# A change to a kernel

A Trainium2 kernel in raw Bass. Each change is traced through the code before it is run; then its result is given, and at the end why.

## The inputs

From the reference program:

~~~python
kernel_name = 'mk_xattn_ffn_d2_seqx_r8_b9f777'
~~~

The reference program's inputs, by name, type and shape:

~~~text
x: float32 [4, 256, 128]
ctx_1024: float32 [4, 256, 128]
L0_xattn_w_cq: float32 [128]
L0_xattn_b_cq: float32 []
L0_xattn_w_c: float32 [128]
L0_xattn_b_c: float32 []
L0_xattn_w_q: float32 [128]
L0_xattn_b_q: float32 []
L0_xattn_W_l: float32 [128, 512]
L0_xattn_b_l: float32 [128]
L0_ffn_Wg: float32 [128, 8]
L0_ffn_W1: float32 [8, 128, 256]
L0_ffn_W2: float32 [8, 128, 256]
L0_ffn_W3: float32 [8, 256, 128]
L1_xattn_W_q: float32 [128, 128]
L1_xattn_W_k: float32 [128, 128]
L1_xattn_W_v: float32 [128, 128]
L1_xattn_W_o: float32 [128, 128]
L1_xattn_b_o: float32 [128]
L1_ffn_kernel: bfloat16 [128, 128]
L1_ffn_input_scale: float32 [1]
L1_ffn_kernel_scale: float32 [1]
L1_ffn_bias: bfloat16 [128]
~~~

## The kernel

This version passes the check below. Parts that the changes do not touch are left out, as marked.

~~~python
import concourse.bass as bass
from concourse import mybir
from contextlib import ExitStack
P = 128
BATCH, SEQ = 4, 256
TOK = BATCH * SEQ
NT = TOK // P
TPB = SEQ // P
HALF = TOK // 2
TPH = NT // 2
E, HID = 8, 256
HB = HID // P
HALVES = ((0, TPH), (TPH, NT))
CHUNKS = ((0, TPH), (TPH, NT - TPB), (NT - TPB, NT))
UNITS = 2 * E
HEADS, HD = 16, 8
HPG = 4
G = HEADS // HPG
QUAD = 32
SHIFT_ROW = 24
WARM_UP = 4
EPS = 1e-5
ATT_SCALE = HD ** -0.5
C_AQ, C_AK, C_ONE, C_IOTA, C_ID = 0, 1, 2, 3, 3 + E
C_ZERO = C_IOTA
N_CONST = C_ID + P
S_WCQ, S_WQ, S_B, S_SIN, S_SK, N_SMALL = 0, 1, 2, 5, 6, 7
def build(nc, x_d, ctx_d, ctxT_d, small_d, wc_d, const_d, wl_d, bl_d, wg_d, w12_d, w3_d,
# ... lines 29 to 32 left out
    ALU = mybir.AluOpType
    ACT = mybir.ActivationFunctionType
    AX = mybir.AxisListType
    stack = ExitStack()
    with stack:
        def sb(name, shape, dt=fp32):
            return stack.enter_context(nc.sbuf_tensor(name, shape, dt))
        def sem(name):
            return stack.enter_context(nc.semaphore(name))
        def plain(ap):
            return ap.bitcast(fp32)
# ... lines 44 to 52 left out
        raw = sb("raw", [P, E * 2 * HID + E * HB * P])
# ... lines 54 to 62 left out
        fb = sb("fb", [P, P], bf16)
        xs = sb("xs", [P, NT, P])
# ... lines 65 to 108 left out
        qs, qa = (keyed[:, (G * HPG + G * n) * SEQ:(G * HPG + G * (n + 1)) * SEQ]
                  .rearrange("p (g q) -> p g q", g=G) for n in range(2))
        N_PROBS = HPG * TPB * SEQ
        probs = raw[:, 0:2 * N_PROBS].rearrange("p (u h k q) -> p u h k q", u=2, h=HPG, k=TPB)
        rest = sb("rest", [P, (4 + G) * SEQ])
        ks = rest[:, 0:2 * SEQ].rearrange("p (u k) -> p u k", u=2)
        hiQ = rest[:, 2 * SEQ:3 * SEQ]
# ... lines 116 to 123 left out
        f16, xq = (cpT[:, n * HALF:(n + 1) * HALF].bitcast(bf16) for n in range(2))
        xqT, fovf = ctxT[:, 0:HALF].bitcast(bf16), ctxT[:, HALF:TOK].bitcast(fp16)
        vflat = vall[:, :, :].rearrange("p t d -> p (t d)")
        yb, yz = (vflat[:, n * HALF:(n + 1) * HALF].bitcast(bf16) for n in range(2))
        fv = ccT
        fe = attT[:, 0:2, :, :].rearrange("p a b c -> p (a b c)")
        fq = attT[:, 2:4, :, :].rearrange("p a b c -> p (a b c)")
# ... lines 131 to 133 left out
        res = cT[:, :].rearrange("p (t d) -> p t d", t=NT)
        lone = {i: stack.enter_context(nc.psum_tensor(f"bank{i}", [P, 512], fp32)) for i in (0, 1, 2, 7)}
        pair = [stack.enter_context(nc.psum_tensor(f"banks{i}{i + 1}", [P, 1024], fp32)) for i in (3, 5)]
# ... lines 137 to 141 left out
        names = """
# ... lines 143 to 147 left out
          route_s uv_ps silu_s hid_s
           y_ps y_w x3T_ps x3T_hi x3T_lo proj_ps q_hi k_hi qs_s ks_s km_act bo_added
          km_pool s1_ps s1_max mT_ps qa_s s2_ps p_s v_s pv_ps o_ev oT_ps den_s ao_s aoT_ps aoT_ev wo_ps x3_s
          rs_s kv_s kovf_s fv_s q_s ovf_s f_s r_s r_pool q_pool nmr_s yz_pool out_pool xq_s fT_ps fT_ev f_ps y_s
          yz_s out_s""".split()
        S = {n: sem(n) for n in names}
        block = stack.enter_context(nc.Block())
        @block.sync
        def _(sp):
            for h in range(2):
                tiles = slice(*HALVES[h])
                sp.dma_start(xs[:, tiles, :], x_d[:, tiles, :]).then_inc(S[f"ld_x{h}"], 16)
            sp.dma_start(ctxT[:, :], ctxT_d).then_inc(S["ld_ctx"], 16)
            sp.dma_start(ctx[:, :, :], ctx_d).then_inc(S["ld_ctx"], 16)
            sp.dma_start(wl[:, :, :], wl_d).then_inc(S["ld_wl"], 16)
            sp.wait_ge(S["ld_x1"], 16)
            sp.wait_ge(S["ld_const"], 16)
            sp.dma_start(w12raw, w12_d).then_inc(S["ld_w12"], 16)
            sp.wait_ge(S["ld_ctx"], 32)
            sp.dma_start(w3raw, w3_d).then_inc(S["ld_w3"], 16)
            sp.wait_ge(S["setup"], 1)
            sp.wait_ge(S["ld_w12"], 16)
            blank = negm[:, :, :, :].rearrange("p u t c -> p (u t c)").unsqueeze(1).broadcast_to([P, 2 * G, HALF])
            sp.dma_start(plain(keyed[:, 0:G * HPG * SEQ]).rearrange("p (n c) -> p n c", n=2 * G), blank)\
                .then_inc(S["km_zero"], 16)
            for c, span in enumerate(CHUNKS):
                if c == 1:
                    sp.wait_ge(S["out_pool"], 1)
                else:
                    sp.wait_ge(S["out_s"], c // 2 + 1)
                sp.dma_start(out_d[:, slice(*span), :], res[:, slice(*span), :]).then_inc(S["stored"], 16)
            sp.wait_ge(S["stored"], 16 * len(CHUNKS))
        @block.gpsimd
        def _(pool):
# ... lines 182 to 185 left out
            pool.memset(vones[:, :, :, HD:HD + 1], 1.0).then_inc(S["setup"], 1)
            def inverse_deviation(n, part, span):
                tiles = slice(*span)
                pool.wait_ge(S["mean_s"], NT * (n - 1) + span[1])
                pool.tensor_scalar(vpe[:, tiles], mv[:, tiles, 1], EPS, None, ALU.add).then_inc(S["var_s"], 1)
                pool.wait_ge(S["var_s"], 2 * (n - 1) + part + 1)
                pool.tensor_tensor(rstd[:, tiles], vpe[:, tiles], expo[:, tiles], ALU.pow).then_inc(S["rstd_s"], 1)
                pool.wait_ge(S["rstd_s"], 2 * (n - 1) + part + 1)
# ... lines 194 to 240 left out
            def masked_keys(m, g, first):
                pool.wait_ge(S["ks_s"], m + 1)
                if not first:
                    pool.wait_ge(S["s2_ps"], 2 * (m - 3))
                for j in range(2, HPG):
                    rows = slice(QUAD * j, QUAD * (j + 1))
                    pool.tensor_tensor(km[rows, g, j, :], ks[rows, g % 2, :],
                                       const[rows, C_ZERO:C_ZERO + 1].broadcast_to([QUAD, SEQ]), ALU.add)\
                        .then_inc(S["km_pool"], 1)
                    pool.wait_ge(S["km_pool"], 2 * m + j - 1)
# ... lines 251 to 278 left out
            cols = slice(0, CHUNKS[0][1] * P)
            pool.wait_ge(S["f_s"], 4)
            pool.tensor_tensor(fq[:, cols], fv[:, cols], fe[:, cols], ALU.add).then_inc(S["r_pool"], 1)
            inverse_deviation(4, 2, CHUNKS[2])
            pool.wait_ge(S["r_pool"], 1)
            pool.tensor_tensor(fq[:, cols], fq[:, cols], fe[:, cols], ALU.subtract).then_inc(S["q_pool"], 1)
            cols, tiles, n = slice(CHUNKS[1][0] * P, CHUNKS[1][1] * P), slice(*CHUNKS[1]), CHUNKS[1][1] - CHUNKS[1][0]
            pool.wait_ge(S["y_s"], 2)
            pool.tensor_tensor(yz[:, cols].rearrange("p (t d) -> p t d", t=n),
                               yb[:, cols].rearrange("p (t d) -> p t d", t=n),
                               fb[:, :].unsqueeze(1).broadcast_to([P, n, P]), ALU.add).then_inc(S["yz_pool"], 1)
            pool.wait_ge(S["yz_pool"], 1)
            pool.tensor_tensor(res[:, tiles, :], xs[:, tiles, :], yz[:, cols].rearrange("p (t d) -> p t d", t=n),
                               ALU.add).then_inc(S["out_pool"], 1)
        @block.scalar
        def _(act):
            act.dma_start(const[:, :], const_d).then_inc(S["ld_const"], 16)
# ... lines 296 to 313 left out
            def w12_hi(*experts):
                act.wait_ge(S["ld_w12"], 16)
                for e in experts:
                    act.copy(w12[:, e, 0, :], w12raw[:, e, :]).then_inc(S["w12_hi"], 1)
            def turned(b):
                act.wait_ge(S["aT_ps"], b + 1)
                act.copy(attT[:, b, :, :], bk[2 + b][:, :]).then_inc(S["aT_ev2"], 1)
            def query_context(h):
                act.wait_ge(S["c2q_ps"], h + 1)
                act.copy(c2qT[:, h * HALF:(h + 1) * HALF], bk[h][:, :]).then_inc(S["c2q_ev"], 1)
# ... lines 324 to 358 left out
            def values_out(h):
                act.wait_ge(S["v_ps"], h + 1)
                act.copy(vall[:, h * TPH:(h + 1) * TPH, :], bk[6 + h][:, :]).then_inc(S["v_ev"], 1)
            def normed_hi(h):
                act.wait_ge(S["xT_ps"], h + 1)
                act.copy(xT[:, 0, h * HALF:(h + 1) * HALF], bk[4 + h][:, :]).then_inc(S["xT_hi"], 1)
# ... lines 365 to 375 left out
            def third_scaled(t):
                act.wait_ge(S["mr3"], t // TPH + 1)
                act.activation(xn[:, t, :], xs[:, t, :], ACT.Identity, scale=rstd[:, t:t + 1],
                               bias=nmr[:, t:t + 1]).then_inc(S["ln3"], 1)
            def logits_out(h):
                act.wait_ge(S["logitT_ps"], h + 1)
                act.copy(logitT[:, h * HALF:(h + 1) * HALF], bk[6][0:E, :]).then_inc(S["logitT_ev"], 1)
            def gap_tanh(h):
                tiles = slice(*HALVES[h])
                act.wait_ge(S["gap_s"], h + 1)
                act.activation(gap[:, 1, tiles], gap[:, 0, tiles], ACT.Tanh, scale=0.5).then_inc(S["gap_tanh"], 1)
            def norm_hi():
                act.wait_ge(S["x3T_ps"], 1)
                act.copy(xT[:, 0, 0:HALF], bk[6][:, :]).then_inc(S["x3T_hi"], 1)
            def later_norm_hi(b):
                act.wait_ge(S["x3T_ps"], b)
                act.copy(xT[:, 0, b * SEQ:(b + 1) * SEQ], bk[7][:, 0:SEQ]).then_inc(S["x3T_hi"], 1)
            def queries_hi(m, bank=0):
                if not (isinstance(m, int) and m == 0):
                    act.wait_ge(S["qs_s"], m)
                act.copy(hiQ.bitcast(r32), bk[bank][:, 0:SEQ]).then_inc(S["q_hi"], 1)
            def keys_hi(m, bank=0):
                if not (isinstance(m, int) and m == 0):
                    act.wait_ge(S["ks_s"], m)
                act.activation(hiK.bitcast(r32), bk[bank][:, SEQ:2 * SEQ], ACT.Identity,
                               bias=const[:, C_ONE:C_ONE + 1]).then_inc(S["k_hi"], 1)
            def proj_hi(m, bank=0):
                act.wait_ge(S["proj_ps"], m + 1)
                queries_hi(m, bank)
                keys_hi(m, bank)
            def masked_keys(m, g, first):
                act.wait_ge(S["ks_s"], m + 1)
                if not first:
                    act.wait_ge(S["s2_ps"], 2 * (m - 3))
                for j in range(2):
                    rows = slice(QUAD * j, QUAD * (j + 1))
                    ins = act.copy(km[rows, g, j, :], ks[rows, g % 2, :])
                ins.then_inc(S["km_act"], 1)
            def exps(m, g, r, first):
                act.wait_ge(S["s2_ps"], 2 * m + r + 1)
                if not first:
                    act.wait_ge(S["pv_ps"], m - 1)
                act.activation(probs[:, g % 2, 2 * r:2 * r + 2, :, :].rearrange("p h k q -> p (h k q)"), pair[r][:, :],
                               ACT.Exp, scale=ATT_SCALE).then_inc(S["p_s"], 1)
            def o_copy(m, g, bank=7):
                act.wait_ge(S["pv_ps"], m + 1)
                act.copy(os_[:, g, :], bk[bank][:, SEQ:2 * SEQ]).then_inc(S["o_ev"], 1)
            def act_batch(b, first, last):
                for g in range(G):
                    m = G * b + g
                    ahead = not (last and g >= 2)
                    if not first or g >= 2:
                        o_copy(m - 2, (g - 2) % G)
                    if ahead:
                        masked_keys(m + 2, (g + 2) % G, first and g < 2)
                    exps(m, g, 0, first and g < 2)
                    if first and g >= 2:
                        later_norm_hi(g)
                    if g == 2 and not first:
                        act.wait_ge(S["aoT_ps"], b)
                        act.copy(aoT[:, :], bk[7][:, 0:SEQ]).then_inc(S["aoT_ev"], 1)
                    if not (last and g >= 1):
                        proj_hi(m + 3)
                    exps(m, g, 1, first and g < 2)
                    if first and g in (1, 2):
                        for t in range(TPB * (g + 1), TPB * (g + 2)):
                            third_scaled(t)
# ... lines 443 to 466 left out
                act_batch(b, False, False)
            act_batch(BATCH - 1, False, True)
            def chunk_norm(c):
                act.wait_ge(S["nmr_s"], c + 1)
                for t in range(*CHUNKS[c]):
                    act.activation(f16[:, t * P:(t + 1) * P], xs[:, t, :], ACT.Identity, scale=rstd[:, t:t + 1],
                                   bias=nmr[:, t:t + 1]).then_inc(S["ln4_act"], 1)
            def chunk_v(c):
                cols = slice(CHUNKS[c][0] * P, CHUNKS[c][1] * P)
                if c < 2:
                    act.wait_ge(S["ln4_act"], CHUNKS[c][1])
                else:
                    act.wait_ge(S["ln4"], TPB)
                act.activation(fv[:, cols], f16[:, cols], ACT.Copy, scale=rs[:, 0:1]).then_inc(S["fv_s"], 1)
            def chunk_overflow(c):
                cols = slice(CHUNKS[c][0] * P, CHUNKS[c][1] * P)
                if c == 0:
                    act.wait_ge(S["q_pool"], 1)
                else:
                    act.wait_ge(S["q_s"], c + 1)
                act.activation(fovf[:, cols], fq[:, cols], ACT.Copy, scale=144.0).then_inc(S["ovf_s"], 1)
            def chunk_turned(c):
                cols = slice(CHUNKS[c][0] * P, CHUNKS[c][1] * P)
                n = (CHUNKS[c][1] - CHUNKS[c][0]) * P // 2
                act.wait_ge(S["fT_ps"], c + 1)
                act.copy(xqT[:, cols], bk[c][:, 0:n].bitcast(bf16)).then_inc(S["fT_ev"], 1)
            def chunk_scaled(c):
                cols = slice(CHUNKS[c][0] * P, CHUNKS[c][1] * P)
                act.wait_ge(S["f_ps"], c + 1)
                act.activation(yb[:, cols], bk[3 + c][:, 0:(CHUNKS[c][1] - CHUNKS[c][0]) * P], ACT.Copy,
                               scale=rs[:, 2:3]).then_inc(S["y_s"], 1)
            for g in range(G - 2, G):
                o_copy(G * (BATCH - 1) + g, g, g - 1)
            chunk_norm(0)
            act.wait_ge(S["aoT_ps"], BATCH)
            act.copy(aoT[:, :], bk[7][:, 0:SEQ]).then_inc(S["aoT_ev"], 1)
            chunk_v(0)
            chunk_norm(1)
            chunk_v(1)
            chunk_v(2)
            for c in range(len(CHUNKS)):
                chunk_overflow(c)
            for c in range(len(CHUNKS)):
                chunk_turned(c)
            for c in range(len(CHUNKS)):
                chunk_scaled(c)
        @block.vector
        def _(dve):
            def moments(n, span, ready):
                if n > 1 and span[0] == 0:
                    dve.wait_ge(S[f"ln{n - 1}"], NT)
                for t in range(*span):
                    ready(t)
                    dve.bn_stats(stats[:, t, :], xs[:, t, :]).then_inc(S["stats_s"], 1)
                for t in range(*span):
                    dve.wait_ge(S["stats_s"], NT * (n - 1) + t + 1)
                    dve.bn_aggr(mv[:, t, :], stats[:, t, :]).then_inc(S["mean_s"], 1)
            def scaled(n, part, span, out=xn):
                dve.wait_ge(S["mean_s"], NT * (n - 1) + span[1])
                dve.wait_ge(S["rstd_s"], 2 * (n - 1) + part + 1)
                for t in range(*span):
                    dve.tensor_scalar(out[:, t, :], xs[:, t, :], mv[:, t, 0:1], rstd[:, t:t + 1],
                                      ALU.subtract, ALU.mult).then_inc(S[f"ln{n}"], 1)
# ... lines 530 to 535 left out
            def keep(h):
                dve.wait_ge(S["cpT_ev"], h + 1)
                dve.tensor_copy(cT[:, h * HALF:(h + 1) * HALF], bk[h][:, :]).then_inc(S["cT_ev2"], 1)
# ... lines 539 to 554 left out
            def turned(b):
                dve.wait_ge(S["aT_ps"], b + 1)
                dve.tensor_copy(attT[:, b, :, :], bk[2 + b][:, :]).then_inc(S["aT_ev"], 1)
# ... lines 558 to 590 left out
            def power_of_two(v, e, scaled_s, count, base):
                dve.wait_ge(S[scaled_s], count)
                dve.tensor_scalar(e.bitcast(i32), v.bitcast(i32), 0x7F800000, None, ALU.bitwise_and)\
                    .then_inc(S["f_s"], 1)
                dve.wait_ge(S["f_s"], base + 1)
                dve.tensor_scalar(e, e, 2.0 ** -6, 1.5 * 2.0 ** 20, ALU.max, ALU.mult).then_inc(S["f_s"], 1)
                dve.wait_ge(S["f_s"], base + 2)
            def round_to_power(v, e, q, base):
                dve.tensor_tensor(q, v, e, ALU.add).then_inc(S["r_s"], 1)
                dve.wait_ge(S["r_s"], base + 1)
                dve.tensor_tensor(q, q, e, ALU.subtract).then_inc(S["q_s"], 1)
            def overflowed(dst, q, ovf, q_s, q_count, ovf_s, count):
                dve.wait_ge(S[q_s], q_count)
                dve.wait_ge(S[ovf_s], count)
                dve.scalar_tensor_tensor(dst, ovf, 0.0, q, ALU.mult, ALU.add).then_inc(S["xq_s"], 1)
# ... lines 606 to 628 left out
            def added_moments(h):
                moments(2, HALVES[h], lambda t: dve.wait_ge(S["z_add"], h + 1))
# ... lines 631 to 699 left out
            def sum_moments(h):
                moments(3, HALVES[h], lambda t: dve.wait_ge(S["y_w"], E * (h + 1)))
# ... lines 702 to 725 left out
            def maxima(m, g, pieces, first):
                for r in pieces:
                    dve.wait_ge(S["s1_ps"], 4 * m + r + 1)
                    if not first:
                        dve.wait_ge(S["mT_ps"], m - 1)
                    c0 = SHIFT_ROW + 2 * QUAD * (r % 2)
                    dve.tensor_reduce(negm[:, g % 2, r // 2, c0:c0 + QUAD + 1:QUAD],
                                      bk[1 + r % 2][:, :].rearrange("p (h k) -> p h k", h=2),
                                      AX.X, ALU.max, negate=True).then_inc(S["s1_max"], 1)
# ... lines 735 to 740 left out
            def normalise(b, t):
                bank = bk[7 * t]
                heads = bank[:, :].rearrange("p (g h r) -> p g h r", g=G, h=HPG)
                dve.wait_ge(S["oT_ps"], 2 * b + t + 1)
                dve.reciprocal(den[:, t, :, :].unsqueeze(3), heads[:, :, :, HD:HD + 1]).then_inc(S["den_s"], 1)
                dve.wait_ge(S["den_s"], 2 * b + t + 1)
                dve.tensor_tensor(ao[:, t, :].rearrange("p (g h d) -> p g h d", g=G, h=HPG),
                                  heads[:, :, :, 0:HD], den[:, t, :, :].unsqueeze(3).broadcast_to([P, G, HPG, HD]),
                                  ALU.mult).then_inc(S["ao_s"], 1)
            def add_attention(b, tiles):
                dve.wait_ge(S["wo_ps"], b + 1)
                dve.wait_ge(S["bo_added"], 2)
                dve.tensor_tensor(xs[:, tiles, :], xs[:, tiles, :],
                                  bk[7][:, 0:SEQ].rearrange("p (t d) -> p t d", t=TPB), ALU.add)\
                    .then_inc(S["x3_s"], 1)
            def dve_batch(b, first, last):
                for g in range(G):
# ... lines 758 to 775 left out
                        maxima(m + 1, (g + 1) % G, (3,), first and g == 0)
                    if g == 1 and not first:
                        normalise(b - 1, 1)
                    if g == 3 and not first:
                        tiles = bass.ds(TPB * (b - 1), TPB) if not last else slice(TPB * (b - 1), TPB * b)
                        add_attention(b - 1, tiles)
            for n in range(UNITS):
# ... lines 783 to 807 left out
            def chunk_out(c):
                cols = slice(CHUNKS[c][0] * P, CHUNKS[c][1] * P)
                tiles = slice(*CHUNKS[c])
                n = CHUNKS[c][1] - CHUNKS[c][0]
                dve.wait_ge(S["y_s"], c + 1)
                dve.tensor_tensor(yz[:, cols].rearrange("p (t d) -> p t d", t=n),
                                  yb[:, cols].rearrange("p (t d) -> p t d", t=n),
                                  fb[:, :].unsqueeze(1).broadcast_to([P, n, P]), ALU.add).then_inc(S["yz_s"], 1)
                dve.wait_ge(S["yz_s"], c // 2 + 1)
                dve.tensor_tensor(res[:, tiles, :], xs[:, tiles, :], yz[:, cols].rearrange("p (t d) -> p t d", t=n),
                                  ALU.add).then_inc(S["out_s"], 1)
            def shift(c):
                tiles = slice(*CHUNKS[c])
                dve.wait_ge(S["rstd_s"], 6 + c + 1)
                dve.scalar_tensor_tensor(nmr[:, tiles], mv[:, tiles, 0], -1.0, rstd[:, tiles], ALU.mult, ALU.mult)\
                    .then_inc(S["nmr_s"], 1)
            def chunk_power(c):
                cols = slice(CHUNKS[c][0] * P, CHUNKS[c][1] * P)
                power_of_two(fv[:, cols], fe[:, cols], "fv_s", c + 1, 2 * (c + 1))
            def chunk_rounded(c):
                cols = slice(CHUNKS[c][0] * P, CHUNKS[c][1] * P)
                round_to_power(fv[:, cols], fe[:, cols], fq[:, cols], c)
            def chunk_overflowed(c):
                cols = slice(CHUNKS[c][0] * P, CHUNKS[c][1] * P)
                q_s, q_count = ("q_pool", 1) if c == 0 else ("q_s", c + 1)
                overflowed(xq[:, cols], fq[:, cols], fovf[:, cols], q_s, q_count, "ovf_s", c + 1)
            for c in range(2):
                moments(4, CHUNKS[c], lambda t: dve.wait_ge(S["x3_s"], t // TPB + 1))
            shift(0)
            for t in range(TPB):
                normalise(BATCH - 1, t)
            shift(1)
            chunk_power(0)
            add_attention(BATCH - 1, slice(NT - TPB, NT))
            moments(4, CHUNKS[2], lambda t: dve.wait_ge(S["x3_s"], BATCH))
            chunk_power(1)
            chunk_rounded(1)
            scaled(4, 2, CHUNKS[2], f16.rearrange("p (t d) -> p t d", t=NT))
            chunk_power(2)
            chunk_rounded(2)
            for c in range(len(CHUNKS)):
                chunk_overflowed(c)
            chunk_out(0)
            chunk_out(2)
        @block.tensor
        def _(pe):
            def three(out, w, x, start, stop):
                pe.matmul(out, w[0], x[0], start=start, stop=False)
                pe.matmul(out, w[0], x[1], start=False, stop=False)
                return pe.matmul(out, w[1], x[0], start=False, stop=stop)
            def turn(ln, out, bank, h):
                for t in range(TPH):
                    pe.wait_ge(S[ln], h * TPH + t + 1)
                    ins = pe.transpose(bk[bank][:, t * P:(t + 1) * P], xn[:, h * TPH + t, :], ident)
                ins.then_inc(S[out], 1)
            def keep_warm(bank, count):
                for _ in range(count):
                    pe.matmul(bk[bank][:, 0:P], ident, ident, start=True, stop=True)
# ... lines 866 to 978 left out
            def up(n, blocks=range(HB)):
                h, e = n // E, n % E
                pe.wait_ge(S["w12_lo"], e + 1)
                cols = slice(h * HALF, (h + 1) * HALF)
                x = (xT[:, 0, cols], xT[:, 1, cols])
                for k in blocks:
                    for w, used in enumerate(("silu_s", "hid_s")):
                        if n > 0:
                            pe.wait_ge(S[used], HB * (n - 1) + k + 1)
                        c0 = w * HID + k * P
                        ins = three(bk[2 * k + w][:, :], (w12[:, e, 0, c0:c0 + P], w12[:, e, 1, c0:c0 + P]),
                                    x, True, True)
                    ins.then_inc(S["uv_ps"], 1)
# ... lines 992 to 1003 left out
            def project(m, g, b, a, late=None, bank=0):
                if a == 0:
                    pe.wait_ge(S["ks_s"], m)
                    pe.wait_ge(S["qs_s"], m)
                if late is not None:
                    pe.wait_ge(S["ao_s"], late)
                cols = slice(b * SEQ, (b + 1) * SEQ) if isinstance(b, int) else bass.ds(SEQ * b, SEQ)
                src = (xT, ctxTs)[a]
                ins = three(bk[bank][:, a * SEQ:(a + 1) * SEQ],
                            (wqk[:, 0, a, g * P:(g + 1) * P], wqk[:, 1, a, g * P:(g + 1) * P]),
                            (src[:, 0, cols], src[:, 1, cols]), True, True)
                if a == 1:
                    ins.then_inc(S["proj_ps"], 1)
            def scores(m, g, r, first):
                pe.wait_ge(S["qs_s"], m + 1)
                if r % 2 == 0:
                    pe.wait_ge(S["km_act"], m + 1)
                else:
                    pe.wait_ge(S["km_pool"], 2 * (m + 1))
                if r == 1 and not first:
                    pe.wait_ge(S["qa_s"], m)
                elif r > 1 or not first:
                    pe.wait_ge(S["s1_max"], 4 * m + r - 1)
                t, pair = r // 2, r % 2
                pe.matmul(bk[1 + r % 2][:, :], qs[:, g, t * P:(t + 1) * P],
                          km[:, g, 2 * pair:2 * pair + 2, :].rearrange("p h k -> p (h k)"),
                          start=True, stop=True).then_inc(S["s1_ps"], 1)
            def turn_maxima(m, g):
                pe.wait_ge(S["s1_max"], 4 * (m + 1))
                for t in range(TPB):
                    ins = pe.transpose(bk[2][:, t * P:(t + 1) * P], negm[:, g % 2, t, :], ident)
                ins.then_inc(S["mT_ps"], 1)
            def shifted_scores(m, g, first):
                pe.wait_ge(S["qa_s"], m + 1)
                for t in range(TPB):
                    for j in range(HPG):
                        if not first and t == 0 and j % 2 == 0:
                            pe.wait_ge(S["p_s"], 2 * (m - 1) + j // 2 + 1)
                        rows = slice(QUAD * j, QUAD * (j + 1))
                        ins = pe.matmul(bk[3 + j][:, t * SEQ:(t + 1) * SEQ], km[rows, g, j, t * P:(t + 1) * P],
                                        qa[rows, g, :], start=True, stop=True, tile_position=(QUAD * j, 0))
                        if t == TPB - 1 and j % 2:
                            ins.then_inc(S["s2_ps"], 1)
            def outputs(m, g, b, first, bank=7):
                pe.wait_ge(S["p_s"], 2 * (m + 1))
                pe.wait_ge(S["v_s"], b + 1)
                if not first and bank == 7:
                    pe.wait_ge(S["o_ev"], m)
                for j in range(HPG):
                    for t in range(TPB):
                        ins = pe.matmul(bk[bank][QUAD * j:QUAD * (j + 1), SEQ:2 * SEQ], vones[:, t, g * HPG + j, :],
                                        probs[:, g % 2, j, t, :], start=t == 0, stop=t == TPB - 1,
                                        tile_position=(0, QUAD * j))
                ins.then_inc(S["pv_ps"], 1)
            def turn_outputs(b, t):
                for g in range(G):
                    ins = pe.transpose(bk[7 * t][:, g * P:(g + 1) * P], os_[:, g, t * P:(t + 1) * P], ident)
                ins.then_inc(S["oT_ps"], 1)
            def turn_normalised(b):
                pe.wait_ge(S["ao_s"], 2 * (b + 1))
                for t in range(TPB):
                    ins = pe.transpose(bk[7][:, t * P:(t + 1) * P], ao[:, t, :], ident)
                ins.then_inc(S["aoT_ps"], 1)
            def output_layer(b):
                pe.wait_ge(S["aoT_ev"], b + 1)
                for t in range(TPB):
                    ins = pe.matmul(bk[7][:, t * P:(t + 1) * P], aoT[:, t * P:(t + 1) * P], wo[:, :],
                                    start=True, stop=True)
                ins.then_inc(S["wo_ps"], 1)
            def pe_batch(b, first, last):
                for g in range(G):
                    m = G * b + g
                    more = not (last and g == G - 1)
                    turn_maxima(m, g)
                    if first and g == 3:
                        pe.wait_ge(S["x3T_lo"], 2)
                    if not first or g >= 2:
                        outputs(m - 2, (g - 2) % G, b if g >= 2 else b - 1, first and g == 2)
                    if more:
                        scores(m + 1, (g + 1) % G, 1, False)
                        scores(m + 1, (g + 1) % G, 2, False)
                    if g == 1 and not first:
                        pe.wait_ge(S["o_ev"], G * b)
                        pe.wait_ge(S["ks_s"], m + 3)
                        turn_outputs(b - 1, 0)
                    shifted_scores(m, g, first and g == 0)
                    if first and g >= 2:
                        pe.wait_ge(S["o_ev"], g - 1)
                        for t in range(TPB):
                            pe.wait_ge(S["ln3"], TPB * g + t + 1)
                            ins = pe.transpose(bk[7][:, t * P:(t + 1) * P], xn[:, TPB * g + t, :], ident)
                        ins.then_inc(S["x3T_ps"], 1)
                    if last and g == G - 1:
                        outputs(m - 1, g - 1, b, False, 1)
                    if more:
                        scores(m + 1, (g + 1) % G, 3, False)
                    if not first:
                        pe.wait_ge(S["o_ev"], m - 1)
                    if g == 1 and not first:
                        turn_outputs(b - 1, 1)
                    if g == 2 and not first:
                        turn_normalised(b - 1)
                    if g == 3 and not first:
                        output_layer(b - 1)
                    if not (last and g >= 1):
                        project(m + 3, (g + 3) % G, b + (g + 3) // G, 0, TPB * b - 1 if g == 1 and not first else None)
                    if not (last and g >= 2):
                        scores(m + 2, (g + 2) % G, 0, False)
                    if not (last and g >= 1):
                        project(m + 3, (g + 3) % G, b + (g + 3) // G, 1)
                    if g == 1 and not first:
                        pe.wait_ge(S["ao_s"], TPB * b)
                    if g == 2 and not first:
                        pe.wait_ge(S["aoT_ev"], b)
                    if g == 3 and not first:
                        pe.wait_ge(S["x3_s"], b)
            pe.wait_ge(S["xT_lo"], 1)
            up(0)
# ... lines 1122 to 1159 left out
            with pe.Fori(1, BATCH - 1) as b:
                pe_batch(b, False, False)
            pe_batch(BATCH - 1, False, True)
            outputs(G * BATCH - 1, G - 1, BATCH - 1, False, 2)
            pe.wait_ge(S["o_ev"], G * BATCH)
            for t in range(TPB):
                turn_outputs(BATCH - 1, t)
            turn_normalised(BATCH - 1)
            output_layer(BATCH - 1)
            pe.wait_ge(S["ident16_s"], 1)
            def chunk_turn(c):
                pe.wait_ge(S["xq_s"], c + 2)
                for t in range(*CHUNKS[c]):
                    c0 = (t - CHUNKS[c][0]) * P // 2
                    ins = pe.transpose(bk[c][:, c0:c0 + P // 2].bitcast(bf16), xq[:, t * P:(t + 1) * P],
                                       ident16[:, :])
                ins.then_inc(S["fT_ps"], 1)
            def chunk_product(c):
                pe.wait_ge(S["fT_ev"], c + 1)
                for t in range(*CHUNKS[c]):
                    c0 = (t - CHUNKS[c][0]) * P
                    ins = pe.matmul(bk[3 + c][:, c0:c0 + P], xqT[:, t * P:(t + 1) * P], kq[:, :],
                                    start=True, stop=True)
                ins.then_inc(S["f_ps"], 1)
            for c in range(len(CHUNKS)):
                chunk_turn(c)
            for c in range(len(CHUNKS)):
                chunk_product(c)
def kernel(**inputs):
    import numpy as np
    import concourse.bacc as bacc
    from concourse import mybir
    from concourse.bass_utils import run_bass_kernel_spmd as run
    a = {k: np.asarray(v) for k, v in inputs.items()}
    def rows(v):
        return np.ascontiguousarray(np.broadcast_to(v.reshape(1, -1), (P, v.size)))
    def tiles(v):
        return np.ascontiguousarray(v.reshape(NT, P, P).transpose(1, 0, 2))
    def stacked(w):
        out = np.zeros((P, G, HPG, 4, HD), w.dtype)
        out[:, :, :, 0:3, :] = w.reshape(P, G, HPG, 1, HD)
        return out.reshape(P, G * P)
    const = np.zeros((P, N_CONST), np.float32)
    row = np.arange(P) % QUAD
    const[:, C_AQ] = -1.0 * (row // HD == 1)
    const[:, C_AK] = -1.0 * (row // HD == 2) + 1.0 * (row == SHIFT_ROW)
    const[:, C_ONE] = row == SHIFT_ROW
    const[:, C_IOTA:C_IOTA + E] = np.arange(E)
    const[:, C_ID:C_ID + P] = np.eye(P)
    small = np.concatenate(
        [a["L0_xattn_w_cq"].reshape(P, 1), a["L0_xattn_w_q"].reshape(P, 1),
         rows(a["L0_xattn_b_cq"]), rows(a["L0_xattn_b_c"]), rows(a["L0_xattn_b_q"]),
         rows(a["L1_ffn_input_scale"]), rows(a["L1_ffn_kernel_scale"])], axis=1)
    arrays = {
        "x": tiles(a["x"]), "ctx": tiles(a["ctx_1024"]), "ctxT": np.ascontiguousarray(a["ctx_1024"].reshape(TOK, P).T),
        "small": small, "wc": rows(a["L0_xattn_w_c"]), "const": const,
        "wl": np.ascontiguousarray(a["L0_xattn_W_l"].T.reshape(4, P, P).transpose(1, 0, 2)),
        "bl": rows(a["L0_xattn_b_l"]), "wg": a["L0_ffn_Wg"],
        "w12": np.ascontiguousarray(np.concatenate([a["L0_ffn_W1"], a["L0_ffn_W2"]], axis=2).transpose(1, 0, 2)),
        "w3": np.ascontiguousarray(a["L0_ffn_W3"].reshape(E, HB, P, P).transpose(2, 0, 1, 3).reshape(P, E, HB * P)),
        "wq": stacked(a["L1_xattn_W_q"]), "wk": stacked(a["L1_xattn_W_k"]), "wv": a["L1_xattn_W_v"],
        "wo": a["L1_xattn_W_o"], "bo": rows(a["L1_xattn_b_o"]), "fk": a["L1_ffn_kernel"], "fb": rows(a["L1_ffn_bias"]),
    }
    nc = bacc.Bacc("TRN2", target_bir_lowering=False, num_devices=1)
    args = [nc.dram_tensor(f"in_{k}", v.shape, mybir.dt.from_np(v.dtype), kind="ExternalInput").ap()
            for k, v in arrays.items()]
    out = nc.dram_tensor("out", (P, NT, P), mybir.dt.float32, kind="ExternalOutput").ap()
    build(nc, *args, out)
    r = run(nc, [{f"in_{k}": np.ascontiguousarray(v) for k, v in arrays.items()}], core_ids=[0])
    return r.results[0]["out"].transpose(1, 0, 2).reshape(BATCH, SEQ, P)
~~~

## The check

Each version is built for the chip and then run in the instruction-level simulator with its race detector on. The run must end, and the outputs must be finite and agree with the reference within bounds. A version can fail by a data race, a semaphore race, a deadlock, NaN or inf, wrong values, a read of memory that it has not written, or a refusal by the build. The simulator fills memory that was never written with NaN and refuses most reads of bytes that still belong to an earlier tile.

## Change 1, to the kernel above

~~~diff
--- before.py
+++ after.py
@@ -12,6 +12,7 @@
 HB = HID // P
 HALVES = ((0, TPH), (TPH, NT))
 CHUNKS = ((0, TPH), (TPH, NT - TPB), (NT - TPB, NT))
+ORDER = (0, 2, 1)
 UNITS = 2 * E
 HEADS, HD = 16, 8
 HPG = 4
@@ -109,7 +110,7 @@
         qs, qa = (keyed[:, (G * HPG + G * n) * SEQ:(G * HPG + G * (n + 1)) * SEQ]
                   .rearrange("p (g q) -> p g q", g=G) for n in range(2))
         N_PROBS = HPG * TPB * SEQ
-        probs = raw[:, 0:2 * N_PROBS].rearrange("p (u h k q) -> p u h k q", u=2, h=HPG, k=TPB)
+        probs = raw[:, 0:3 * N_PROBS].rearrange("p (u h k q) -> p u h k q", u=3, h=HPG, k=TPB)
         rest = sb("rest", [P, (4 + G) * SEQ])
         ks = rest[:, 0:2 * SEQ].rearrange("p (u k) -> p u k", u=2)
         hiQ = rest[:, 2 * SEQ:3 * SEQ]
@@ -148,7 +149,7 @@
           route_s uv_ps silu_s hid_s
            y_ps y_w x3T_ps x3T_hi x3T_lo proj_ps q_hi k_hi qs_s ks_s km_act bo_added
           km_pool s1_ps s1_max mT_ps qa_s s2_ps p_s v_s pv_ps o_ev oT_ps den_s ao_s aoT_ps aoT_ev wo_ps x3_s
-          rs_s kv_s kovf_s fv_s q_s ovf_s f_s r_s r_pool q_pool nmr_s yz_pool out_pool xq_s fT_ps fT_ev f_ps y_s
+          rs_s kv_s kovf_s fv_s q_s ovf_s f_s r_s r_pool nmr_s xq_s fT_ps fT_ev f_ps y_s
           yz_s out_s""".split()
         S = {n: sem(n) for n in names}
         block = stack.enter_context(nc.Block())
@@ -170,12 +171,9 @@
             blank = negm[:, :, :, :].rearrange("p u t c -> p (u t c)").unsqueeze(1).broadcast_to([P, 2 * G, HALF])
             sp.dma_start(plain(keyed[:, 0:G * HPG * SEQ]).rearrange("p (n c) -> p n c", n=2 * G), blank)\
                 .then_inc(S["km_zero"], 16)
-            for c, span in enumerate(CHUNKS):
-                if c == 1:
-                    sp.wait_ge(S["out_pool"], 1)
-                else:
-                    sp.wait_ge(S["out_s"], c // 2 + 1)
-                sp.dma_start(out_d[:, slice(*span), :], res[:, slice(*span), :]).then_inc(S["stored"], 16)
+            for i, c in enumerate(ORDER):
+                sp.wait_ge(S["out_s"], i + 1)
+                sp.dma_start(out_d[:, slice(*CHUNKS[c]), :], res[:, slice(*CHUNKS[c]), :]).then_inc(S["stored"], 16)
             sp.wait_ge(S["stored"], 16 * len(CHUNKS))
         @block.gpsimd
         def _(pool):
@@ -280,16 +278,6 @@
             pool.wait_ge(S["f_s"], 4)
             pool.tensor_tensor(fq[:, cols], fv[:, cols], fe[:, cols], ALU.add).then_inc(S["r_pool"], 1)
             inverse_deviation(4, 2, CHUNKS[2])
-            pool.wait_ge(S["r_pool"], 1)
-            pool.tensor_tensor(fq[:, cols], fq[:, cols], fe[:, cols], ALU.subtract).then_inc(S["q_pool"], 1)
-            cols, tiles, n = slice(CHUNKS[1][0] * P, CHUNKS[1][1] * P), slice(*CHUNKS[1]), CHUNKS[1][1] - CHUNKS[1][0]
-            pool.wait_ge(S["y_s"], 2)
-            pool.tensor_tensor(yz[:, cols].rearrange("p (t d) -> p t d", t=n),
-                               yb[:, cols].rearrange("p (t d) -> p t d", t=n),
-                               fb[:, :].unsqueeze(1).broadcast_to([P, n, P]), ALU.add).then_inc(S["yz_pool"], 1)
-            pool.wait_ge(S["yz_pool"], 1)
-            pool.tensor_tensor(res[:, tiles, :], xs[:, tiles, :], yz[:, cols].rearrange("p (t d) -> p t d", t=n),
-                               ALU.add).then_inc(S["out_pool"], 1)
         @block.scalar
         def _(act):
             act.dma_start(const[:, :], const_d).then_inc(S["ld_const"], 16)
@@ -411,11 +399,13 @@
                     rows = slice(QUAD * j, QUAD * (j + 1))
                     ins = act.copy(km[rows, g, j, :], ks[rows, g % 2, :])
                 ins.then_inc(S["km_act"], 1)
-            def exps(m, g, r, first):
+            def exps(m, g, r, first, slot=None):
                 act.wait_ge(S["s2_ps"], 2 * m + r + 1)
-                if not first:
-                    act.wait_ge(S["pv_ps"], m - 1)
-                act.activation(probs[:, g % 2, 2 * r:2 * r + 2, :, :].rearrange("p h k q -> p (h k q)"), pair[r][:, :],
+                if slot is None:
+                    slot = g % 2
+                    if not first:
+                        act.wait_ge(S["pv_ps"], m - 1)
+                act.activation(probs[:, slot, 2 * r:2 * r + 2, :, :].rearrange("p h k q -> p (h k q)"), pair[r][:, :],
                                ACT.Exp, scale=ATT_SCALE).then_inc(S["p_s"], 1)
             def o_copy(m, g, bank=7):
                 act.wait_ge(S["pv_ps"], m + 1)
@@ -424,11 +414,12 @@
                 for g in range(G):
                     m = G * b + g
                     ahead = not (last and g >= 2)
-                    if not first or g >= 2:
+                    final = last and g == G - 1
+                    if (not first or g >= 2) and not final:
                         o_copy(m - 2, (g - 2) % G)
                     if ahead:
                         masked_keys(m + 2, (g + 2) % G, first and g < 2)
-                    exps(m, g, 0, first and g < 2)
+                    exps(m, g, 0, first and g < 2, 2 if final else None)
                     if first and g >= 2:
                         later_norm_hi(g)
                     if g == 2 and not first:
@@ -436,7 +427,7 @@
                         act.copy(aoT[:, :], bk[7][:, 0:SEQ]).then_inc(S["aoT_ev"], 1)
                     if not (last and g >= 1):
                         proj_hi(m + 3)
-                    exps(m, g, 1, first and g < 2)
+                    exps(m, g, 1, first and g < 2, 2 if final else None)
                     if first and g in (1, 2):
                         for t in range(TPB * (g + 1), TPB * (g + 2)):
                             third_scaled(t)
@@ -467,49 +458,48 @@
                 act_batch(b, False, False)
             act_batch(BATCH - 1, False, True)
             def chunk_norm(c):
-                act.wait_ge(S["nmr_s"], c + 1)
+                act.wait_ge(S["nmr_s"], 1)
                 for t in range(*CHUNKS[c]):
                     act.activation(f16[:, t * P:(t + 1) * P], xs[:, t, :], ACT.Identity, scale=rstd[:, t:t + 1],
                                    bias=nmr[:, t:t + 1]).then_inc(S["ln4_act"], 1)
             def chunk_v(c):
                 cols = slice(CHUNKS[c][0] * P, CHUNKS[c][1] * P)
-                if c < 2:
-                    act.wait_ge(S["ln4_act"], CHUNKS[c][1])
+                if c == 1:
+                    act.wait_ge(S["ln4_act"], TPB)
                 else:
-                    act.wait_ge(S["ln4"], TPB)
+                    act.wait_ge(S["ln4"], TPH + TPB * (c // 2))
                 act.activation(fv[:, cols], f16[:, cols], ACT.Copy, scale=rs[:, 0:1]).then_inc(S["fv_s"], 1)
             def chunk_overflow(c):
                 cols = slice(CHUNKS[c][0] * P, CHUNKS[c][1] * P)
-                if c == 0:
-                    act.wait_ge(S["q_pool"], 1)
-                else:
-                    act.wait_ge(S["q_s"], c + 1)
+                act.wait_ge(S["q_s"], ORDER.index(c) + 2)
                 act.activation(fovf[:, cols], fq[:, cols], ACT.Copy, scale=144.0).then_inc(S["ovf_s"], 1)
             def chunk_turned(c):
                 cols = slice(CHUNKS[c][0] * P, CHUNKS[c][1] * P)
                 n = (CHUNKS[c][1] - CHUNKS[c][0]) * P // 2
-                act.wait_ge(S["fT_ps"], c + 1)
+                act.wait_ge(S["fT_ps"], ORDER.index(c) + 1)
                 act.copy(xqT[:, cols], bk[c][:, 0:n].bitcast(bf16)).then_inc(S["fT_ev"], 1)
             def chunk_scaled(c):
                 cols = slice(CHUNKS[c][0] * P, CHUNKS[c][1] * P)
-                act.wait_ge(S["f_ps"], c + 1)
+                act.wait_ge(S["f_ps"], ORDER.index(c) + 1)
                 act.activation(yb[:, cols], bk[3 + c][:, 0:(CHUNKS[c][1] - CHUNKS[c][0]) * P], ACT.Copy,
                                scale=rs[:, 2:3]).then_inc(S["y_s"], 1)
-            for g in range(G - 2, G):
-                o_copy(G * (BATCH - 1) + g, g, g - 1)
-            chunk_norm(0)
+            for g in range(G - 3, G):
+                o_copy(G * (BATCH - 1) + g, g, (7, 1, 2)[g - 1])
+            chunk_v(0)
+            chunk_norm(1)
             act.wait_ge(S["aoT_ps"], BATCH)
             act.copy(aoT[:, :], bk[7][:, 0:SEQ]).then_inc(S["aoT_ev"], 1)
-            chunk_v(0)
-            chunk_norm(1)
             chunk_v(1)
+            chunk_overflow(0)
             chunk_v(2)
-            for c in range(len(CHUNKS)):
-                chunk_overflow(c)
-            for c in range(len(CHUNKS)):
-                chunk_turned(c)
-            for c in range(len(CHUNKS)):
-                chunk_scaled(c)
+            chunk_overflow(2)
+            chunk_turned(0)
+            chunk_overflow(1)
+            chunk_turned(2)
+            chunk_scaled(0)
+            chunk_scaled(2)
+            chunk_turned(1)
+            chunk_scaled(1)
         @block.vector
         def _(dve):
             def moments(n, span, ready):
@@ -776,6 +766,8 @@
                         maxima(m + 1, (g + 1) % G, (3,), first and g == 0)
                     if g == 1 and not first:
                         normalise(b - 1, 1)
+                    if last and g == 3:
+                        moments(4, CHUNKS[0], lambda t: dve.wait_ge(S["x3_s"], t // TPB + 1))
                     if g == 3 and not first:
                         tiles = bass.ds(TPB * (b - 1), TPB) if not last else slice(TPB * (b - 1), TPB * b)
                         add_attention(b - 1, tiles)
@@ -809,11 +801,11 @@
                 cols = slice(CHUNKS[c][0] * P, CHUNKS[c][1] * P)
                 tiles = slice(*CHUNKS[c])
                 n = CHUNKS[c][1] - CHUNKS[c][0]
-                dve.wait_ge(S["y_s"], c + 1)
+                dve.wait_ge(S["y_s"], ORDER.index(c) + 1)
                 dve.tensor_tensor(yz[:, cols].rearrange("p (t d) -> p t d", t=n),
                                   yb[:, cols].rearrange("p (t d) -> p t d", t=n),
                                   fb[:, :].unsqueeze(1).broadcast_to([P, n, P]), ALU.add).then_inc(S["yz_s"], 1)
-                dve.wait_ge(S["yz_s"], c // 2 + 1)
+                dve.wait_ge(S["yz_s"], ORDER.index(c) + 1)
                 dve.tensor_tensor(res[:, tiles, :], xs[:, tiles, :], yz[:, cols].rearrange("p (t d) -> p t d", t=n),
                                   ALU.add).then_inc(S["out_s"], 1)
             def shift(c):
@@ -826,29 +818,35 @@
                 power_of_two(fv[:, cols], fe[:, cols], "fv_s", c + 1, 2 * (c + 1))
             def chunk_rounded(c):
                 cols = slice(CHUNKS[c][0] * P, CHUNKS[c][1] * P)
-                round_to_power(fv[:, cols], fe[:, cols], fq[:, cols], c)
+                if c == 0:
+                    dve.wait_ge(S["r_pool"], 1)
+                    dve.tensor_tensor(fq[:, cols], fq[:, cols], fe[:, cols], ALU.subtract).then_inc(S["q_s"], 1)
+                else:
+                    round_to_power(fv[:, cols], fe[:, cols], fq[:, cols], ORDER.index(c))
             def chunk_overflowed(c):
                 cols = slice(CHUNKS[c][0] * P, CHUNKS[c][1] * P)
-                q_s, q_count = ("q_pool", 1) if c == 0 else ("q_s", c + 1)
-                overflowed(xq[:, cols], fq[:, cols], fovf[:, cols], q_s, q_count, "ovf_s", c + 1)
-            for c in range(2):
-                moments(4, CHUNKS[c], lambda t: dve.wait_ge(S["x3_s"], t // TPB + 1))
-            shift(0)
+                count = ORDER.index(c) + 1
+                overflowed(xq[:, cols], fq[:, cols], fovf[:, cols], "q_s", count + 1, "ovf_s", count)
+            f16t = f16.rearrange("p (t d) -> p t d", t=NT)
+            moments(4, CHUNKS[1], lambda t: dve.wait_ge(S["x3_s"], t // TPB + 1))
+            scaled(4, 0, CHUNKS[0], f16t)
+            shift(1)
             for t in range(TPB):
                 normalise(BATCH - 1, t)
-            shift(1)
             chunk_power(0)
             add_attention(BATCH - 1, slice(NT - TPB, NT))
             moments(4, CHUNKS[2], lambda t: dve.wait_ge(S["x3_s"], BATCH))
+            chunk_rounded(0)
+            scaled(4, 2, CHUNKS[2], f16t)
             chunk_power(1)
-            chunk_rounded(1)
-            scaled(4, 2, CHUNKS[2], f16.rearrange("p (t d) -> p t d", t=NT))
             chunk_power(2)
             chunk_rounded(2)
-            for c in range(len(CHUNKS)):
-                chunk_overflowed(c)
-            chunk_out(0)
-            chunk_out(2)
+            chunk_overflowed(0)
+            chunk_overflowed(2)
+            chunk_rounded(1)
+            chunk_overflowed(1)
+            for c in ORDER:
+                chunk_out(c)
         @block.tensor
         def _(pe):
             def three(out, w, x, start, stop):
@@ -1044,17 +1042,20 @@
                                         qa[rows, g, :], start=True, stop=True, tile_position=(QUAD * j, 0))
                         if t == TPB - 1 and j % 2:
                             ins.then_inc(S["s2_ps"], 1)
-            def outputs(m, g, b, first, bank=7):
-                pe.wait_ge(S["p_s"], 2 * (m + 1))
+            def outputs(m, g, b, first, bank=7, heads=range(HPG), slot=None):
+                pe.wait_ge(S["p_s"], 2 * m + (heads[-1] // 2 + 1))
                 pe.wait_ge(S["v_s"], b + 1)
                 if not first and bank == 7:
                     pe.wait_ge(S["o_ev"], m)
-                for j in range(HPG):
+                if slot is None:
+                    slot = g % 2
+                for j in heads:
                     for t in range(TPB):
                         ins = pe.matmul(bk[bank][QUAD * j:QUAD * (j + 1), SEQ:2 * SEQ], vones[:, t, g * HPG + j, :],
-                                        probs[:, g % 2, j, t, :], start=t == 0, stop=t == TPB - 1,
+                                        probs[:, slot, j, t, :], start=t == 0, stop=t == TPB - 1,
                                         tile_position=(0, QUAD * j))
-                ins.then_inc(S["pv_ps"], 1)
+                if heads[-1] == HPG - 1:
+                    ins.then_inc(S["pv_ps"], 1)
             def turn_outputs(b, t):
                 for g in range(G):
                     ins = pe.transpose(bk[7 * t][:, g * P:(g + 1) * P], os_[:, g, t * P:(t + 1) * P], ident)
@@ -1077,8 +1078,10 @@
                     turn_maxima(m, g)
                     if first and g == 3:
                         pe.wait_ge(S["x3T_lo"], 2)
+                    final = last and g == G - 1
                     if not first or g >= 2:
-                        outputs(m - 2, (g - 2) % G, b if g >= 2 else b - 1, first and g == 2)
+                        outputs(m - 2, (g - 2) % G, b if g >= 2 else b - 1, first and g == 2,
+                                heads=range(2) if final else range(HPG))
                     if more:
                         scores(m + 1, (g + 1) % G, 1, False)
                         scores(m + 1, (g + 1) % G, 2, False)
@@ -1093,11 +1096,11 @@
                             pe.wait_ge(S["ln3"], TPB * g + t + 1)
                             ins = pe.transpose(bk[7][:, t * P:(t + 1) * P], xn[:, TPB * g + t, :], ident)
                         ins.then_inc(S["x3T_ps"], 1)
-                    if last and g == G - 1:
-                        outputs(m - 1, g - 1, b, False, 1)
+                    if final:
+                        outputs(m - 2, g - 2, b, False, heads=range(2, HPG))
                     if more:
                         scores(m + 1, (g + 1) % G, 3, False)
-                    if not first:
+                    if not first and not final:
                         pe.wait_ge(S["o_ev"], m - 1)
                     if g == 1 and not first:
                         turn_outputs(b - 1, 1)
@@ -1105,6 +1108,8 @@
                         turn_normalised(b - 1)
                     if g == 3 and not first:
                         output_layer(b - 1)
+                    if final:
+                        outputs(m - 1, g - 1, b, False, 1)
                     if not (last and g >= 1):
                         project(m + 3, (g + 3) % G, b + (g + 3) // G, 0, TPB * b - 1 if g == 1 and not first else None)
                     if not (last and g >= 2):
@@ -1115,7 +1120,7 @@
                         pe.wait_ge(S["ao_s"], TPB * b)
                     if g == 2 and not first:
                         pe.wait_ge(S["aoT_ev"], b)
-                    if g == 3 and not first:
+                    if g == 3 and not first and not last:
                         pe.wait_ge(S["x3_s"], b)
             pe.wait_ge(S["xT_lo"], 1)
             up(0)
@@ -1160,31 +1165,35 @@
             with pe.Fori(1, BATCH - 1) as b:
                 pe_batch(b, False, False)
             pe_batch(BATCH - 1, False, True)
-            outputs(G * BATCH - 1, G - 1, BATCH - 1, False, 2)
+            outputs(G * BATCH - 1, G - 1, BATCH - 1, False, 2, range(2), 2)
+            outputs(G * BATCH - 1, G - 1, BATCH - 1, False, 2, range(2, HPG), 2)
             pe.wait_ge(S["o_ev"], G * BATCH)
-            for t in range(TPB):
-                turn_outputs(BATCH - 1, t)
+            turn_outputs(BATCH - 1, 0)
+            pe.wait_ge(S["x3_s"], BATCH - 1)
+            turn_outputs(BATCH - 1, 1)
             turn_normalised(BATCH - 1)
             output_layer(BATCH - 1)
             pe.wait_ge(S["ident16_s"], 1)
             def chunk_turn(c):
-                pe.wait_ge(S["xq_s"], c + 2)
+                pe.wait_ge(S["xq_s"], ORDER.index(c) + 2)
                 for t in range(*CHUNKS[c]):
                     c0 = (t - CHUNKS[c][0]) * P // 2
                     ins = pe.transpose(bk[c][:, c0:c0 + P // 2].bitcast(bf16), xq[:, t * P:(t + 1) * P],
                                        ident16[:, :])
                 ins.then_inc(S["fT_ps"], 1)
             def chunk_product(c):
-                pe.wait_ge(S["fT_ev"], c + 1)
+                pe.wait_ge(S["fT_ev"], ORDER.index(c) + 1)
                 for t in range(*CHUNKS[c]):
                     c0 = (t - CHUNKS[c][0]) * P
                     ins = pe.matmul(bk[3 + c][:, c0:c0 + P], xqT[:, t * P:(t + 1) * P], kq[:, :],
                                     start=True, stop=True)
                 ins.then_inc(S["f_ps"], 1)
-            for c in range(len(CHUNKS)):
-                chunk_turn(c)
-            for c in range(len(CHUNKS)):
-                chunk_product(c)
+            chunk_turn(0)
+            chunk_turn(2)
+            chunk_product(0)
+            chunk_product(2)
+            chunk_turn(1)
+            chunk_product(1)
 def kernel(**inputs):
     import numpy as np
     import concourse.bacc as bacc
~~~

### Trace

1. The diff, hunk by hunk.
- `ORDER = (0, 2, 1)` is added. `probs` grows from two slots of `raw` to three.
- Semaphores `q_pool`, `yz_pool` and `out_pool` go. SP stores chunks in `ORDER` on `out_s`.
- Pool loses chunk 0's subtract and chunk 1's output.
- `exps` takes a `slot`; m=15 uses slot 2 without the `pv_ps` wait. ACT's final trip skips `o_copy(13)`, which moves behind both `exps(15)`.
- The ACT tail is reordered. `chunk_norm(0)` becomes a DVE `scaled(4, 0, ...)`.
- DVE runs `moments(4, CHUNKS[0])` inside the last batch, and its tail is reordered.
- PE: `outputs` is split by heads. In the final trip the wait on `o_ev` is skipped, and `outputs(14)` moves behind `output_layer(2)`. The `x3_s` wait moves to between the two `turn_outputs`. The chunk turns and products are reordered.

2. Space of `raw`. It has 8*2*256 + 8*2*128 = 6144 columns. `N_PROBS` = 4*2*256 = 2048, so three slots take exactly 6144. Slot 2 covers columns 4096 to 6143, past the old probs. Other views of `raw` are in lines left out, and nothing printed puts a live second-layer value there.

3. Slot 2 write and read. `exps(15, 3, r, ..., 2)` writes heads 2r and 2r+1 of slot 2. `outputs(15, ..., range(2), 2)` waits `p_s` >= 30+1 = 31, and the second half waits 32. Both read `probs[:, slot, ...]` with slot 2. `outputs(13)` reads slot 1, which m=15 no longer overwrites, so the dropped `pv_ps` wait leaves no probs hazard.

4. `outputs` counts. `heads=range(HPG)` gives `p_s` >= 2m+2, as before. For m=13 the halves need 27 and 28. `pv_ps` rises only when `heads[-1] == 3`, giving 14 after the second half. Each head writes its own 32-partition quadrant, so the split does not break an accumulation group.

5. Chunk counters. `q_s`: the constant's quantisation gives 1, then chunks 0, 2, 1 give 2, 3, 4; `ORDER.index(c) + 2` asks for the same. `r_s` reaches 2 for chunk 2 and 3 for chunk 1, matching `base + 1`. `ln4` reaches 4, then 6, matching `TPH + TPB * (c // 2)`. `f_s` is consumed in order 0, 1, 2, and Pool's `f_s` >= 4 follows `chunk_power(0)`. `ovf_s`, `xq_s`, `fT_ps`, `fT_ev`, `f_ps`, `y_s`, `yz_s` and `out_s` all advance in `ORDER` on both sides.

6. Can the tails deadlock? ACT's `chunk_overflow(0)` needs `q_s` 2 from `chunk_rounded(0)`, which needs `r_pool`, then `chunk_power(0)` and `fv_s` 1, all earlier. `chunk_power(2)` needs `chunk_v(2)`, behind `chunk_overflow(0)`, already satisfied. `overflowed(1)` needs ACT `chunk_overflow(1)` behind `chunk_turned(0)`, which needs `xq_s` 2 only. `chunk_product(2)` needs `fT_ev` 2 from `chunk_turned(2)`, which precedes `chunk_scaled(0)`. `add_attention(3)` needs `aoT_ev` 4, issued before `chunk_v(1)`. No cycle appears.

7. Early moments. `moments(4, CHUNKS[0])` waits `ln3` >= 8 and `x3_s` 1 and 2, reached in earlier batches. `stats_s` and `mean_s` still run in tile order. `scaled(4, 0)` needs `mean_s` 28 and `rstd_s` 7, and `shift(1)` needs 8. Pool's calls for parts 0 and 1 are in lines left out, but the counts are those the earlier tail used.

8. The removed `o_ev` wait. Before, the final trip (g=3, m=15) ran `pe.wait_ge(S["o_ev"], m - 1)`, that is 14, so `o_copy(13)` had finished reading `bk[7][:, SEQ:2 * SEQ]` before `output_layer(2)` wrote `bk[7][:, 0:SEQ]`. The new PE order is `outputs(13)` first half, `shifted_scores(15)`, `outputs(13)` second half (`pv_ps` = 14), then `output_layer(2)`, then `outputs(14)` in bank 1. ACT runs `exps(15, ..., 0)`, `exps(15, ..., 1)`, then `o_copy(13)` on `pv_ps` >= 14.

9. Does another wait order `output_layer(2)` with `o_copy(13)`? The copy's last edge from PE is `pv_ps` 14, which precedes the output layer. `output_layer(2)` itself waits only on `aoT_ev` >= 3, met in the g=2 trip. PE next waits on `o_ev` after it, at 16 in the tail. So a PE write and an ACT read of bank 7, on all four quadrants, are unordered.

10. Columns 0:256 and 256:512 are disjoint, so is that enough? Bank 7 is one 512-column fp32 tensor, 2 KiB per partition. The Trainium skill's PSUM page states that two engines on one bank and quadrant collide even at disjoint columns, and asks for a guard by bank rather than by address. The kernel does this elsewhere: `pe.wait_ge(S["aoT_ev"], b)` at the end of g=2 protects a copy of columns 0:256 from the next `outputs` in columns 256:512.

11. A second pair at the same place: DVE's `add_attention(2)` reads `bk[7][:, 0:SEQ]` after `wo_ps` 3, also unordered with `o_copy(13)`. `moments(4, CHUNKS[0])` delays it on DVE, which is no order against ACT. The same page counts two reads by different engines as a collision.

12. Remaining bank checks. `turn_outputs(3, 1)` into bank 7 comes after `o_ev` 16 and `x3_s` 3. `outputs(14)` in bank 1 follows `s1_max` 64 from `turn_maxima(15)`. `outputs(15)` in bank 2 follows `qa_s` 16. Chunk turns use banks 0, 2, 1 after `o_ev` 16, and products use banks 3, 5, 4 after `p_s` 32.

13. Weighing. Counts, slots and tail order hold. The standing fault is bank 7: `output_layer(2)` on PE, and `add_attention(2)` on DVE, against the moved `o_copy(13)` on ACT, with the one ordering wait skipped by `not final`. Actual overlap depends on timing, because ACT is first held by two exps, but no semaphore orders the accesses. The forecast is a data race as a PSUM bank conflict, with some chance of a pass if only byte overlap or real-time overlap is judged.

Verdict before the run: it fails with a data race (chance of passing: 33 in 100).

### Result

The version failed with a data race.

~~~text
PsumBankConflict: PSUM bank conflict (core 0): Activation READ(bank7) and the earlier PE WRITE(bank7) both use PSUM bank 3, partitions 0-31, and nothing orders them: the earlier instruction is PE instruction #918 and engine Activation is only synchronized with PE instructions through #916.
Prior Instruction I-3194 :  PE Matmult out=[dt.float32@bank7_set+128:[[512, 128], [1, 128]]] in=[dt.float32@wo_set:[[128, 128], [1, 128]], dt.float32@aoT_set+128:[[256, 128], [1, 128]]] start_tensor_calc=True stop_tensor_calc=True tile_size=(128, 128) tile_position=(0, 0)  update:S[wo_ps]++1
Current Instruction I-778 : ACT TensorCopy wait:S[pv_ps]>=14 out=[dt.float32@rest_set+1280:[[2048, 128], [1, 256]]] in=[dt.float32@bank7_set+256:[[512, 128], [1, 256]]]  update:S[o_ev]++1
~~~

## Trying a fix

Steps 8 and 9 found it: PE #918 is `output_layer(2)`'s second matmul, I-778 is `o_copy(13)` at `pv_ps` >= 14, and ACT knows PE only through #916. Tensor `bank7` is PSUM bank 3. PE must wait for `o_ev` 14 first; that also orders step 11's `add_attention(2)`.

~~~diff
--- before.py
+++ after.py
@@ -1101,5 +1101,5 @@
                     if more:
                         scores(m + 1, (g + 1) % G, 3, False)
-                    if not first and not final:
+                    if not first:
                         pe.wait_ge(S["o_ev"], m - 1)
                     if g == 1 and not first:
~~~

PE waits for `o_ev` 14 before `output_layer(2)`; `wo_ps` 3 carries that order to DVE. The wait can be met: `shifted_scores(15)` and both halves of `outputs(13)` precede it, so ACT can finish `exps(15)` twice and then `o_copy(13)`. No count changes. The remaining risk is a second fault later in the reordered tails, where some buffers' users are in left-out lines; the printed counts and bank guards hold there. Chance of passing: 85 in 100.

The patched version passed the check.

The pass confirms that the restored `o_ev` wait closes the pair, with both final `exps` free to finish first; it proves no left-out line, and the patched version was not run on a chip. The patch cures the fault. It gives up the skipped wait, so `outputs(14)` in bank 1 is held too. "PE must wait for `o_ev` 14 first" is too strong: a wait on ACT for `wo_ps` 3 before `o_copy(13)` would order the reported pair too, though step 11's pair would then need a wait of its own.

## Why change 1 failed

Two engines are kept apart by PSUM bank and quadrant, not by address: the Trainium skill's PSUM page states it, and the checker judged it so. Before the change, `pe.wait_ge(S["o_ev"], m - 1)` kept `output_layer(2)` behind `o_copy(13)` in the final trip.

A chip would be harmed if the two overlap: that page reports colliding reads mostly wrong and error 1004. Whether they would overlap was not measured.

The trace in hindsight. Step 8 decided it, step 9 looked for another edge and found none, and step 10 supplied the rule of bank and quadrant. The result settles the doubt in step 13 about disjoint bytes: the checker counts the bank. These counts hold when recounted: `raw` 6144 columns, `p_s` 31 and 32, `pv_ps` 14, `ln4` 4 and 6, `q_s` 2, 3, 4, `mean_s` 28. Step 11's second pair is not named by the message; in the patched version `wo_ps` 3 comes after the wait for `o_ev` 14, which orders it as well. Steps 2 and 7 rest partly on left-out lines.

To carry over. When a wait is skipped for one trip and its evacuating copy moves later, list every later access by another engine to that PSUM bank in a quadrant that the copy reads, at any columns, and find the wait or chain of waits that still orders it with the copy.
